# Attention loop: per-head tiles for the turned probabilities, and the turns of heads 2 and 3 run one unit earlier

A Trainium2 kernel in Tile, reviewed for correctness before it was run.

## The reference

~~~python
import numpy as np
import jax
import jax.numpy as jnp
def _softmax(x, axis=-1):
    return jax.nn.softmax(x, axis=axis)
def _gelu(x):
    return jax.nn.gelu(x, approximate=True)
def _silu(x):
    return jax.nn.silu(x)
def _sigmoid(x):
    return jax.nn.sigmoid(x)
def _layernorm(x, axis=-1, eps=1e-05):
    m = jnp.mean(x, axis=axis, keepdims=True)
    v = jnp.var(x, axis=axis, keepdims=True)
    return (x - m) / jnp.sqrt(v + eps)
def _scatter_add(tgt, idx, src, axis=0):
    return tgt.at[idx].add(src)
def _segment_sum(src, seg, n):
    return jax.ops.segment_sum(src, seg, n)
kernel_name = 'mk_flamingo_gated_d1_seqx_r2_4d1db9'
def setup_inputs(seed: int=0):
    np.random.seed(seed)
    _w = jnp.asarray
    def _rec_inputs():
        import jax
        import jax.numpy as jnp
        _rk = jax.random.key(seed)
        x = -0.0002928 + 1 * jax.random.normal(jax.random.fold_in(_rk, 1), (8, 512, 512), jnp.float32)
        _lenS = 512 - jax.random.randint(jax.random.fold_in(_rk, 7), (8,), 0, max(1, 512 // 4) + 1, jnp.int32)
        _lenS2 = 512 - jax.random.randint(jax.random.fold_in(_rk, 8), (8,), 0, max(1, 512 // 4) + 1, jnp.int32)
        _ctx_1024P = jax.random.normal(jax.random.fold_in(_rk, 11), (8, 16, 512), jnp.float32)
        _ctx_1024c = jax.random.dirichlet(jax.random.fold_in(_rk, 511), 0.3 * jnp.ones((16,), jnp.float32), (8, 512))
        _ctx_1024t = jnp.einsum('bsk,bkd->bsd', _ctx_1024c, _ctx_1024P)
        _ctx_1024t = _ctx_1024t * jax.lax.rsqrt(jnp.mean(jnp.square(_ctx_1024t)) + 1e-12) * 0.953939
        ctx_1024 = -1.39393e-06 + 0.999914 * (_ctx_1024t + 0.3 * jax.random.normal(jax.random.fold_in(_rk, 611), (8, 512, 512), jnp.float32))
        _g = jax.random.normal(jax.random.fold_in(_rk, 9001), (2, 1), jnp.float32)
        _g = jnp.sign(_g) * jnp.maximum(jnp.abs(_g), 1.0) + (_g == 0) * 1.0
        g_xattn = _g[0]
        g_ffn = _g[1]
        return (x, ctx_1024, g_xattn, g_ffn)
    x, ctx_1024, g_xattn, g_ffn = _rec_inputs()
    def _L0_xattn_setup():
        import jax, jax.numpy as jnp
        import numpy as np
        import math
        EMBED_DIM = 512
        NUM_HEADS = 16
        HEAD_DIM = EMBED_DIM // NUM_HEADS
        SCALE = math.sqrt(HEAD_DIM)
        key = jax.random.key(seed)
        ks = jax.random.split(key, 12)
        B, S, D = (2, 1024, EMBED_DIM)
        s = 1.0 / math.sqrt(D)
        return {'query': jax.random.normal(ks[0], (B, S, D), jnp.float32), 'key': jax.random.normal(ks[1], (B, S, D), jnp.float32), 'value': jax.random.normal(ks[2], (B, S, D), jnp.float32), 'Wq': jax.random.normal(ks[3], (D, D), jnp.float32) * s, 'bq': jax.random.normal(ks[4], (D,), jnp.float32) * 0.01, 'Wk': jax.random.normal(ks[5], (D, D), jnp.float32) * s, 'bk': jax.random.normal(ks[6], (D,), jnp.float32) * 0.01, 'Wv': jax.random.normal(ks[7], (D, D), jnp.float32) * s, 'bv': jax.random.normal(ks[8], (D,), jnp.float32) * 0.01, 'Wo': jax.random.normal(ks[9], (D, D), jnp.float32) * s, 'bo': jax.random.normal(ks[10], (D,), jnp.float32) * 0.01}
    _L0_xattn_all = _L0_xattn_setup()
    _L0_xattn_in = {k: v for k, v in _L0_xattn_all.items() if k in ('Wq', 'bq', 'Wk', 'bk', 'Wv', 'bv', 'Wo', 'bo')}
    del _L0_xattn_all
    def _L0_ffn_setup():
        import jax, jax.numpy as jnp
        import numpy as np
        import math
        E = 8
        K = 2
        CF = 1.2
        D = 512
        H = 2048
        key = jax.random.key(seed)
        k0, k1, k2, k3 = jax.random.split(key, 4)
        B, T = (8, 1024)
        x_btd = jax.random.normal(k0, (B, T, D), jnp.float32)
        Wr = jax.random.normal(k1, (D, E), jnp.float32) / np.sqrt(D)
        br = jnp.zeros((E,), jnp.float32)
        W1 = jax.random.normal(k2, (E, D, H), jnp.float32) / np.sqrt(D)
        b1 = jnp.zeros((E, H), jnp.float32)
        W2 = jax.random.normal(k3, (E, H, D), jnp.float32) / np.sqrt(H)
        b2 = jnp.zeros((E, D), jnp.float32)
        return dict(x_btd=x_btd, Wr=Wr, br=br, W1=W1, b1=b1, W2=W2, b2=b2)
    _L0_ffn_all = _L0_ffn_setup()
    _L0_ffn_in = {k: v for k, v in _L0_ffn_all.items() if k in ('Wr', 'br', 'W1', 'b1', 'W2', 'b2')}
    del _L0_ffn_all
    return {'x': x, 'ctx_1024': ctx_1024, 'g_xattn': g_xattn, 'g_ffn': g_ffn, 'L0_xattn_Wq': _L0_xattn_in['Wq'], 'L0_xattn_bq': _L0_xattn_in['bq'], 'L0_xattn_Wk': _L0_xattn_in['Wk'], 'L0_xattn_bk': _L0_xattn_in['bk'], 'L0_xattn_Wv': _L0_xattn_in['Wv'], 'L0_xattn_bv': _L0_xattn_in['bv'], 'L0_xattn_Wo': _L0_xattn_in['Wo'], 'L0_xattn_bo': _L0_xattn_in['bo'], 'L0_ffn_Wr': _L0_ffn_in['Wr'], 'L0_ffn_br': _L0_ffn_in['br'], 'L0_ffn_W1': _L0_ffn_in['W1'], 'L0_ffn_b1': _L0_ffn_in['b1'], 'L0_ffn_W2': _L0_ffn_in['W2'], 'L0_ffn_b2': _L0_ffn_in['b2']}
def reference(x, ctx_1024, g_xattn, g_ffn, L0_xattn_Wq, L0_xattn_bq, L0_xattn_Wk, L0_xattn_bk, L0_xattn_Wv, L0_xattn_bv, L0_xattn_Wo, L0_xattn_bo, L0_ffn_Wr, L0_ffn_br, L0_ffn_W1, L0_ffn_b1, L0_ffn_W2, L0_ffn_b2):
    import jax
    import jax.numpy as jnp
    def _L0_xattn_ref(query, key, value, Wq, bq, Wk, bk, Wv, bv, Wo, bo):
        import jax, jax.numpy as jnp
        import numpy as np
        import math
        EMBED_DIM = 512
        NUM_HEADS = 16
        HEAD_DIM = EMBED_DIM // NUM_HEADS
        SCALE = math.sqrt(HEAD_DIM)
        B, S, D = query.shape
        H, Hd = (NUM_HEADS, HEAD_DIM)
        def proj(x, W, b):
            return (x @ W.T + b).reshape(B, S, H, Hd).transpose(0, 2, 1, 3)
        Q = proj(query, Wq, bq)
        K = proj(key, Wk, bk)
        V = proj(value, Wv, bv)
        scores = jnp.einsum('bhqd,bhkd->bhqk', Q, K) / SCALE
        attn = jax.nn.softmax(scores, axis=-1)
        out = jnp.einsum('bhqk,bhkd->bhqd', attn, V)
        out = out.transpose(0, 2, 1, 3).reshape(B, S, D)
        return out @ Wo.T + bo
    def _L0_ffn_ref(x_btd, Wr, br, W1, b1, W2, b2):
        import jax, jax.numpy as jnp
        import numpy as np
        import math
        E = 8
        K = 2
        CF = 1.2
        D = 512
        H = 2048
        B, T, Dm = x_btd.shape
        N = B * T
        x = x_btd.reshape(N, Dm)
        cap = int(math.ceil(CF * N / E))
        probs = jax.nn.softmax(x @ Wr + br, axis=-1)
        gates, ids = jax.lax.top_k(probs, K)
        flat_ids = ids.reshape(-1)
        flat_g = gates.reshape(-1)
        M = N * K
        order = jnp.lexsort((-flat_g, flat_ids))
        s_ids = flat_ids[order]
        s_tok = (order // K).astype(jnp.int32)
        s_g = flat_g[order]
        counts = jnp.bincount(flat_ids, length=E)
        starts = jnp.concatenate([jnp.zeros((1,), counts.dtype), jnp.cumsum(counts)[:-1]])
        rank = jnp.arange(M) - starts[s_ids]
        valid = rank < cap
        pos = jnp.where(valid, s_ids * cap + rank, E * cap)
        disp_tok = jnp.zeros((E * cap + 1,), jnp.int32).at[pos].set(s_tok)[:E * cap]
        disp_g = jnp.zeros((E * cap + 1,), x.dtype).at[pos].set(s_g)[:E * cap]
        xg = x[disp_tok].reshape(E, cap, Dm)
        h = jax.nn.silu(jnp.einsum('ecd,edh->ech', xg, W1) + b1[:, None, :])
        out = jnp.einsum('ech,ehd->ecd', h, W2) + b2[:, None, :]
        gated = out * disp_g.reshape(E, cap, 1)
        y = jnp.zeros((N, Dm), x.dtype).at[disp_tok].add(gated.reshape(E * cap, Dm))
        return y.reshape(B, T, Dm)
    x = x + jnp.tanh(g_xattn[0]) * _L0_xattn_ref(_layernorm(x, axis=-1), ctx_1024, ctx_1024, L0_xattn_Wq, L0_xattn_bq, L0_xattn_Wk, L0_xattn_bk, L0_xattn_Wv, L0_xattn_bv, L0_xattn_Wo, L0_xattn_bo)
    x = x + jnp.tanh(g_ffn[0]) * _L0_ffn_ref(_layernorm(x, axis=-1), L0_ffn_Wr, L0_ffn_br, L0_ffn_W1, L0_ffn_b1, L0_ffn_W2, L0_ffn_b2)
    return x
_drawn_inputs = setup_inputs
def setup_inputs(seed=0):
    import zlib
    import numpy as np
    out = dict(_drawn_inputs(seed))
    spreads = {'L0_ffn_br': (0.0, 0.1), 'L0_ffn_b1': (0.0, 0.376), 'L0_ffn_b2': (0.0, 0.1)}
    factors = {'L0_xattn_bq': 22.62, 'L0_xattn_bk': 64.0, 'L0_xattn_bv': 5.125, 'L0_xattn_bo': 5.907}
    for name, (base, spread) in spreads.items():
        noise = np.random.default_rng([zlib.crc32(name.encode()), seed]).standard_normal(out[name].shape)
        drawn = base * np.exp(spread * noise) if base else spread * noise
        out[name] = jnp.asarray(drawn.astype(out[name].dtype))
    for name, factor in factors.items():
        out[name] = (out[name] * factor).astype(out[name].dtype)
    return out
~~~

## The kernel before

This version deadlocked:

~~~text
DeadlockException: Deadlock detected!
Tile pt_391 (needed by I-392, InstMatmult from kernel.py::195) is waiting for a slot of tag 'pt' (without tag= or offset=, a tile's tag is its name) of pool 'ps_t' (bufs=1); all of that tag's slots are held by pt_378.
Tile pr3_376 (needed by I-377, InstActivation from kernel.py::310) is waiting for a slot of tag 'pr3' (without tag= or offset=, a tile's tag is its name) of pool 'probs' (bufs=2); all of that tag's slots are held by pr3_300, pr3_338.
If the tiles on a line above must be live at the same time, raise bufs= for their tag or give some of them another tag.
  line 1060, in kernel: with tile.TileContext(nc) as tc:
~~~

Parts that the change does not touch are left out, as marked.

~~~python
from contextlib import ExitStack
import concourse.bass as bass
import concourse.tile as tile
from concourse import mybir
from concourse.masks import make_identity
from concourse._compat import with_exitstack
F32 = mybir.dt.float32
BF16 = mybir.dt.bfloat16
I32 = mybir.dt.int32
AF = mybir.ActivationFunctionType
ALU = mybir.AluOpType
AX = mybir.AxisListType
PSUM = bass.MemoryType.PSUM
DRAM = bass.MemoryType.DRAM
P = 128
B, S, D = 8, 512, 512
NH, HD = 16, 32
QH = P // HD
VH = 2
DC = D // P
TT = S // P
NT = B * TT
E, HID = 8, 2048
HC = HID // P
CAP = 615
CH = 308
C2 = 2 * CH
NST = 5
COLS = [min(P, C2 - s * P) for s in range(NST)]
BL = 32
LB = [c // DC for c in COLS]
ROWS = [P, P, P, P, 112]
SPARE = NST * P
EPS = 1e-5
SCALE = 1.0 / float(HD) ** 0.5
BITS = 30
LEVEL = 3
NC = (1 << LEVEL) - 1
NONE = 1024
@with_exitstack
def gated_block(ctx: ExitStack, tc: tile.TileContext, a: dict, out: bass.AP):
    nc = tc.nc
    const = ctx.enter_context(tc.tile_pool(name="const", bufs=1))
    keep = ctx.enter_context(tc.tile_pool(name="keep", bufs=1))
    dram = ctx.enter_context(tc.tile_pool(name="dram", bufs=1, space=DRAM))
    ident = const.tile([P, P], F32, name="ident")
    make_identity(nc, ident)
    nhalf = const.tile([P, 1], F32, name="nhalf")
    nc.gpsimd.memset(nhalf, -0.5)
    def rows_of(ap, n, name):
        t = const.tile([P, n], F32, name=name)
        nc.sync.dma_start(out=t, in_=ap.partition_broadcast(P))
        return t
    logits = keep.tile([P, NT, E], F32, name="logits")
    probs_e = keep.tile([P, NT, E], F32, name="probs_e")
    gate = keep.tile([P, NT, E], F32, name="gate")
    xn_rows = dram.tile([B * S + SPARE, D + E], F32, name="xn_rows")
# ... lines 58 to 61 left out
    br_c = const.tile([P, 1], F32, name="br_c")
    wr = const.tile([P, DC, HD], F32, name="wr")
    for t in (br_c, wr):
        nc.gpsimd.memset(t, 0.0)
    def iota(name, shape, pattern, base=0, per_row=0, dt=F32):
        t = const.tile(shape, dt, name=name)
# ... lines 68 to 80 left out
    behind = const.tile([P, P], BF16, name="behind")
    nc.vector.tensor_tensor(behind, at_r, at_c, ALU.is_ge)
    nc.vector.tensor_scalar(behind, behind, -1.0, None, ALU.mult)
    all_p = const.tile([P, P], BF16, name="all_p")
    nc.gpsimd.memset(all_p, 1.0)
    ones = const.tile([P, NT], F32, name="ones")
    nc.gpsimd.memset(ones, 1.0)
    steps = iota("steps", [P, NC], [[1, NC]], base=1, dt=I32)
    none = const.tile([P, D + E], F32, name="none")
# ... lines 90 to 99 left out
    def choose_max(pool, b):
        mx = pool.tile([P, TT], F32, tag="mx", name="mx")
# ... lines 102 to 108 left out
    def choose_probs(pool, b):
        pr = probs_e[:, b * TT : (b + 1) * TT, :]
        sm = pool.tile([P, TT], F32, tag="sm", name="sm")
# ... lines 112 to 114 left out
        weight = pool.tile([P, TT, E], F32, tag="weight", name="weight")
# ... lines 116 to 119 left out
    def choose_largest(pool, b, k):
        shape = [P, TT, E]
        p = probs_e[:, b * TT : (b + 1) * TT, :]
        if k:
            rest = pool.tile(shape, F32, tag="rest", name="rest")
            nc.vector.scalar_tensor_tensor(rest, chosen[b, 0], -2.0, p, ALU.mult, ALU.add)
            p = rest
        m = pool.tile([P, TT], F32, tag="m", name="m")
        nc.vector.tensor_reduce(m, p, AX.X, ALU.max)
        oh = chosen[b, k] = pool.tile(shape, F32, tag=f"oh{k}", name=f"oh{k}")
# ... lines 130 to 137 left out
    def choose_gates(b):
        oh0, oh1 = chosen.pop((b, 0)), chosen.pop((b, 1))
        g = gate[:, b * TT : (b + 1) * TT, :]
        nc.vector.tensor_tensor(oh0, oh0, oh1, ALU.add)
        nc.vector.tensor_tensor(g, probs_e[:, b * TT : (b + 1) * TT, :], oh0, ALU.mult)
        nc.vector.scalar_tensor_tensor(g, oh0, -1.0, g, ALU.add, ALU.add)
    with ExitStack() as at:
        wts = at.enter_context(tc.tile_pool(name="wts", bufs=1))
        acts = at.enter_context(tc.tile_pool(name="acts", bufs=2))
        probs = at.enter_context(tc.tile_pool(name="probs", bufs=2))
        small = at.enter_context(tc.tile_pool(name="small", bufs=4))
        ps_s = at.enter_context(tc.tile_pool(name="ps_s", bufs=2, space=PSUM))
        ps_t = at.enter_context(tc.tile_pool(name="ps_t", bufs=1, space=PSUM))
        ps_p = at.enter_context(tc.tile_pool(name="ps_p", bufs=1, space=PSUM))
        ps_o = at.enter_context(tc.tile_pool(name="ps_o", bufs=2, space=PSUM))
        x_in, ctx_t, xn_t, q_t, k_t, v_s, o_t = {}, {}, {}, {}, {}, {}, {}
        w = {}
        def load_w(n, first=0, end=D):
            if first == 0:
                w[n] = wts.tile([P, DC, D], F32, name=f"w{n}")
# ... lines 158 to 161 left out
        def load_ctx(b, parts=1):
            ctx_t[b] = acts.tile([P, DC, S], F32, tag="ctx_t", name=f"ctx_t{b}")
# ... lines 164 to 168 left out
        def load_x(b, j, use):
            t = acts.tile([P, D], F32, tag=f"x_{use}", name=f"x_{use}", bufs=2 + 2 * use)
            nc.sync.dma_start(out=t, in_=a["x"][b, j * P : (j + 1) * P, :])
            x_in[use, b, j] = t
        def load_bias(n):
            t = wts.tile([P, DC], F32, name=f"b{n}")
# ... lines 175 to 177 left out
        def norm_stats(key, src):
            mv = small.tile([P, 2], F32, name="mv")
            st = small.tile([P, 6], F32, name="bnst")
            nc.vector.bn_stats(st, src)
            nc.vector.bn_aggr(mv, st)
            rstd = small.tile([P, 1], F32, name="rstd")
# ... lines 184 to 186 left out
        def norm_apply(key):
            src, mv, rstd = stat.pop(key)
            xn = probs.tile([P, D], F32, tag="xn", name="xn", bufs=3)
            nc.vector.tensor_scalar(xn, src, mv[:, 0:1], rstd, ALU.subtract, ALU.mult)
            return xn
        def turned(src):
            pt = ps_t.tile([P, DC, P], F32, tag="pt", name="pt")
            for c in range(DC):
                nc.tensor.transpose(pt[:, c, :], src[:, c * P : (c + 1) * P], ident)
            return pt
        rows_n = {}
        def ln1_stats(b, j):
            norm_stats((1, b, j), x_in.pop((1, b, j)))
        def ln1_apply(b, j):
            rows_n[1, b, j] = norm_apply((1, b, j))
        def ln1_turn(b, j):
            if j == 0:
                xn_t[b] = acts.tile([P, DC, S], F32, tag="xn_t", name=f"xn_t{b}")
            pt = turned(rows_n.pop((1, b, j)))
            nc.scalar.copy(xn_t[b][:, :, j * P : (j + 1) * P], pt)
        def ln2_stats(b, j):
            norm_stats((2, b, j), x_in[2, b, j])
        def ln2_apply(b, j):
            t = b * TT + j
            xn = norm_apply((2, b, j))
            nc.sync.dma_start(out=out[t * P : (t + 1) * P, :], in_=x_in.pop((2, b, j)))
            nc.sync.dma_start(out=xn_rows[t * P : (t + 1) * P, :D], in_=xn)
            rows_n[2, b, j] = xn
        def ln2_turn(b, j):
            if j == 0:
                rows_n[3, b] = probs.tile([P, DC, TT, P], F32, tag="xn2_t", name="xn2_t", bufs=1)
            pt = turned(rows_n.pop((2, b, j)))
            nc.scalar.copy(rows_n[3, b][:, :, j, :], pt)
        def route(b):
            xt = rows_n.pop((3, b))
            pl = ps_t.tile([P, S], F32, tag="pt", name="pl")[:, :P]
            for c in range(DC):
                for j in range(TT):
                    nc.tensor.matmul(
                        pl[j * HD : (j + 1) * HD, :],
                        lhsT=wr[:, c, :],
                        rhs=xt[:, c, j, :],
                        start=(c == 0),
                        stop=(c == DC - 1),
                    )
            lt = small.tile([P, P], F32, name="lt", bufs=1)
            nc.scalar.activation(lt, pl, AF.Identity, bias=br_c)
            rows_n[4, b] = lt
        def route_turn(b):
            pl = ps_t.tile([P, S], F32, tag="pt", name="pl_t")[:, :P]
            nc.tensor.transpose(pl, rows_n.pop((4, b)), ident)
            nc.vector.tensor_copy(
                logits[:, b * TT : (b + 1) * TT, :], pl.rearrange("p (j e) -> p j e", j=TT)[:, :, :E]
            )
        def group(lhs, rhs, ps=None):
            if ps is None:
                ps = ps_p.tile([P, S], F32, tag="pj", name="pj")
            for ic in range(DC):
                nc.tensor.matmul(ps, lhsT=lhs(ic), rhs=rhs(ic), start=(ic == 0), stop=(ic == DC - 1))
            return ps
        def cols(i):
            return slice(i * P, (i + 1) * P)
        def proj_q(b, c, ps=None):
            ps = group(lambda ic: w["q"][:, ic, cols(c)], lambda ic: xn_t[b][:, ic, :], ps)
            q_t[b, c] = acts.tile([P, S], F32, tag="q_t", name="q_t")
            nc.scalar.activation(
                q_t[b, c].rearrange("p (t j q) -> p t q j", t=TT, q=DC),
                ps.rearrange("p (t q j) -> p t q j", t=TT, q=DC),
                AF.Identity,
                bias=bq[:, c : c + 1],
                scale=SCALE,
            )
        def proj_k(b, c, ps=None):
            ps = group(lambda ic: w["k"][:, ic, cols(c)], lambda ic: ctx_t[b][:, ic, :], ps)
            k_t[b, c] = acts.tile([P, S], F32, tag="k_t", name="k_t")
            nc.scalar.activation(
                k_t[b, c].rearrange("p (g c i) -> p c g i", g=DC, c=DC),
                ps.rearrange("p (c g i) -> p c g i", g=DC, c=DC),
                AF.Identity,
                bias=bk[:, c : c + 1],
            )
        def proj_v(b, j, ps=None):
            if j == 0:
                v_s[b] = acts.tile([P, TT, D], F32, tag="v_s", name=f"v_s{b}")
            ps = group(lambda ic: ctx_t[b][:, ic, cols(j)], lambda ic: w["v"][:, ic, :], ps)
            nc.vector.tensor_tensor(v_s[b][:, j, :], ps, bv_b, ALU.add)
        def add_bo(b, j):
            x = x_in[2, b, j]
            nc.gpsimd.tensor_tensor(x, x, bo_b, ALU.add)
        def proj_o(b, j, ps=None):
            x = x_in[2, b, j]
            ps = group(lambda ic: o_t[b][:, ic, cols(j)], lambda ic: w["o"][:, ic, :], ps)
            nc.vector.scalar_tensor_tensor(x, ps, tg_x, x, ALU.mult, ALU.add)
        p_sb, laid_p, p_t, sums, values = {}, {}, {}, {}, {}
        def scores(u):
            b, c, qc = u
            if qc == 0:
                sums[b, c] = small.tile([P, TT, QH], F32, name="sums", bufs=2)
            ps = [ps_s.tile([P, 2, S], F32, tag="s", name="s") for _ in range(2)]
            for i in range(QH):
                r = slice(i * HD, (i + 1) * HD)
                nc.tensor.matmul(
                    ps[i // 2][:, i % 2, :],
                    lhsT=q_t[b, c][r, cols(qc)],
                    rhs=k_t[b, c][r, :],
                    start=True,
                    stop=True,
                )
            nm = small.tile([P, QH], F32, name="nm")
            for i in range(2):
                nc.vector.tensor_reduce(nm[:, 2 * i : 2 * i + 2], ps[i], AX.X, ALU.max, negate=True)
            return ps, nm
        def soften(u, ps, nm):
            b, c, qc = u
            pr = probs.tile([P, DC, VH, P], F32, tag="pr", name="pr")
            for i in range(QH):
                to, of = pr[:, :, i, :] if i < VH else None, ps[i // 2][:, i % 2, :]
                if i < VH:
                    of = of.rearrange("p (g k) -> p g k", g=DC)
                else:
                    p_sb[u, i] = probs.tile([P, S], F32, tag=f"pr{i}", name=f"pr{i}")
                    to = p_sb[u, i].rearrange("p (c g k) -> p g c k", c=DC, g=DC)
                    of = of.rearrange("p (g c k) -> p g c k", c=DC, g=DC)
                nc.scalar.activation(
                    to, of, AF.Exp, bias=nm[:, i : i + 1], accum_out=sums[b, c][:, qc, i : i + 1]
                )
                if i == VH - 1:
                    laid_p[u] = probs.tile([P, DC, VH, P], F32, tag="laid_p", name="laid_p")
                    for g in (0, 2, 1, 3):
                        (nc.sync if g < 2 else nc.scalar).dma_start(
                            out=laid_p[u][g * BL : (g + 1) * BL].rearrange("p q h k -> p (q h k)"),
                            in_=pr[:, g].rearrange("p h k -> p (h k)"),
                        )
        def turn_heads(u):
            p_t[u] = probs.tile([P, QH, TT, P], F32, tag="p_t", name="p_t")
            laid = laid_p.pop(u)
            for i in range(VH):
                nc.vector.transpose(
                    p_t[u][:, i].rearrange("p c (q j) -> p q c j", q=DC),
                    laid[:, :, i].rearrange("p q (c i) -> p q c i", c=DC),
                )
        def turn_head(u, i):
            pt = turned(p_sb.pop((u, i)))
            nc.scalar.copy(
                p_t[u][:, i].rearrange("p c (q j) -> p c q j", q=DC), pt.rearrange("p c (j q) -> p c q j", q=DC)
            )
        def weighted(u):
            b, c, qc = u
            if qc == 0:
                values[b, c] = ps_o.tile([P, S], F32, tag="po", name="po")
            pt = p_t.pop(u)
            for kc in range(TT):
                for i in range(QH):
                    h = QH * c + i
                    nc.tensor.matmul(
                        values[b, c][i * HD : (i + 1) * HD, cols(qc)],
                        lhsT=v_s[b][:, kc, h * HD : (h + 1) * HD],
                        rhs=pt[:, i, kc, :],
                        start=(kc == 0),
                        stop=(kc == TT - 1),
                    )
        def over_sums(b, c):
            rc = small.tile([P, TT, QH], F32, name="rc", bufs=2)
            nc.vector.reciprocal(rc, sums.pop((b, c)))
            wide = small.tile([P, TT, QH, HD], F32, name="wide", bufs=1)
            nc.gpsimd.tensor_copy(wide, rc.unsqueeze(3).to_broadcast([P, TT, QH, HD]))
            return wide
        def divide(b, c, wide):
            if c == 0:
                o_t[b] = acts.tile([P, DC, S], F32, tag="o_t", name=f"o_t{b}")
            pt = ps_t.tile([P, TT, P], F32, tag="pt", name="pt_r")
            for qc in range(TT):
                nc.tensor.transpose(pt[:, qc, :], wide[:, qc, :, :].rearrange("p h d -> p (h d)"), ident)
            over = probs.tile([P, S], F32, tag="over", name="over", bufs=1)
            nc.scalar.copy(
                over.rearrange("p (t q j) -> p t q j", t=TT, q=DC),
                pt.rearrange("p t (j q) -> p t q j", q=DC),
            )
            nc.vector.tensor_tensor(o_t[b][:, c, :], values.pop((b, c)), over, ALU.mult)
        pre, main, more = {}, {}, {}
        def put(table, b, t, f, *args):
            n = b * DC * TT + t
            assert n < B * DC * TT
            table.setdefault(n, []).append((f, *args))
        def put_ln2(b, when, b_at, j, t):
            put(more, b_at, t - 4, add_bo, b, j)
            put(main, b_at, t, proj_o, b, j)
            put(pre, b_at, t + 1, ln2_stats, b, j)
            put(pre, b_at, t + 2, ln2_apply, b, j)
            put(more, b_at, t + 3, ln2_turn, b, j)
            if j == TT - 1:
                put(more, b_at, when[0], route, b)
                put(more, b_at, when[1], route_turn, b)
                put(pre, b_at, when[2], choose_max, small, b)
                put(more, b_at, when[2], choose_exp, b)
                put(pre, b_at, when[3], choose_probs, small, b)
                if len(when) > 4:
                    put(pre, b_at, when[4], choose_largest, small, b, 0)
                    put(pre, b_at, when[5], choose_largest, small, b, 1)
                    put(pre, b_at, when[6], choose_gates, b)
        for b in range(B):
            for c in range(DC):
                t = c * TT
                if b * DC + c + 1 < B * DC:
                    put(main, b, t, proj_q, *divmod(b * DC + c + 1, DC))
                    put(main, b, t + 1, proj_k, *divmod(b * DC + c + 1, DC))
                if b + 1 < B:
                    put(main, b, t + 2, proj_v, b + 1, c)
                    if b:
                        put_ln2(b - 1, (19, 21, 22, 23, 25, 26, 27), b, c, t + 3)
            if b + 1 < B:
                for j, at_t in enumerate(((1, 2, 3), (2, 4, 5), (3, 6, 7), (9, 10, 11))):
                    put(pre, b, at_t[0], ln1_stats, b + 1, j)
                    put(pre, b, at_t[1], ln1_apply, b + 1, j)
                    put(more, b, at_t[2], ln1_turn, b + 1, j)
        for j, t in enumerate((2, 3, 6, 7)):
            put_ln2(B - 2, (11, 13, 14, 15), B - 1, j, t)
        for j in range(TT):
            put(more, B - 1, 12 + j, add_bo, B - 1, j)
        def loads(b, c, qc):
            if (c, qc) == (2, 2) and b + 2 < B:
                load_ctx(b + 2, DC)
            if qc == 0:
                if b + 1 < B and c == 0:
                    for j in range(2, TT):
                        load_x(b + 1, j, 1)
                if b + 2 < B and c == 3:
                    for j in range(2):
                        load_x(b + 2, j, 1)
                if c == DC - 1:
                    for j in range({B - 1: TT, B - 2: 2}.get(b, 1)):
                        load_x(b, j, 2)
                elif b == B - 1 and c == 0:
                    load_x(b - 1, 2, 2)
                    load_x(b - 1, 3, 2)
                elif 0 < b < B - 1:
                    load_x(b - 1, c + 1, 2)
        with tc.manual_schedule():
            bk = load_bias("k")
            bq = load_bias("q")
            load_w("k", 0, P)
            load_ctx(0, DC)
            bv_b = wts.tile([P, D], F32, name="bv_b")
            nc.sync.dma_start(out=bv_b, in_=a["bv"].partition_broadcast(P))
            load_w("v")
            for j in range(TT):
                load_x(0, j, 1)
            load_w("q", 0, P)
            load_w("k", P, D)
            load_w("q", P, D)
            load_ctx(1)
            for j in range(2):
                load_x(1, j, 1)
            load_w("o")
            bo_b = wts.tile([P, D], F32, name="bo_b")
            nc.sync.dma_start(out=bo_b, in_=a["bo"].partition_broadcast(P))
            late_loads()
            nc.gpsimd.tensor_scalar(bq, bq, SCALE, None, ALU.mult)
            def other():
                return ps_o.tile([P, S], F32, tag="po", name="pj_o")
            proj_k(0, 0)
            ln1_stats(0, 0)
            ln1_stats(0, 1)
            ln1_apply(0, 0)
            ln1_stats(0, 2)
            ln1_apply(0, 1)
            proj_v(0, 0, other())
            ln1_stats(0, 3)
            ln1_apply(0, 2)
            proj_v(0, 1)
            ln1_turn(0, 0)
            ln1_apply(0, 3)
            for j in range(1, TT):
                ln1_turn(0, j)
            proj_q(0, 0, other())
            units = [(b, c, qc) for b in range(B) for c in range(DC) for qc in range(TT)]
            soften(units[0], *scores(units[0]))
            proj_v(0, 2)
            proj_v(0, 3, other())
            nc.gpsimd.tensor_scalar(bo_b, bo_b, tg_x, None, ALU.mult)
            last = B - 1
            for n in range(len(units) + 2):
                if n < len(units):
                    loads(*units[n])
                done = units[n - 1] if 0 < n <= len(units) else None
                if done:
                    turn_heads(done)
                nxt = units[n + 1] if n + 1 < len(units) else None
                if nxt:
                    ps, nm = scores(nxt)
                for f, *args in pre.pop(n, ()):
                    f(*args)
                of = units[n - 2] if n > 1 else None
                if of:
                    weighted(of)
                    if of[2] == TT - 1:
                        wide = over_sums(*of[:2])
                if nxt:
                    soften(nxt, ps, nm)
                if done:
                    turn_head(done, 2)
                if n == len(units):
                    choose_largest(small, last - 1, 0)
                    choose_largest(small, last - 1, 1)
                    choose_gates(last - 1)
                for f, *args in main.pop(n, ()):
                    f(*args)
                if done:
                    turn_head(done, 3)
                if of and of[2] == TT - 1:
                    divide(*of[:2], wide)
                for f, *args in more.pop(n, ()):
                    f(*args)
            assert not pre and not main and not more
            banks = [ps_s.tile([P, 2, S], F32, tag="s", name="s_o")[:, 0, :] for _ in range(2)]
            banks.append(ps_p.tile([P, S], F32, tag="pj", name="pj"))
            banks.append(ps_o.tile([P, S], F32, tag="po", name="po"))
            def project(j):
                proj_o(last, j, banks[j])
                ln2_stats(last, j)
                ln2_apply(last, j)
            project(0)
            project(1)
            project(2)
            ln2_turn(last, 0)
            project(3)
            for j in range(1, TT):
                ln2_turn(last, j)
            route(last)
            route_turn(last)
            choose_max(small, last)
            choose_exp(last)
            choose_probs(small, last)
            choose_largest(small, last, 0)
            choose_largest(small, last, 1)
            choose_gates(last)
            nc.scalar.activation(small.tile([P, 1], F32, name="idle"), tg_f, AF.Silu)
    rt = ctx.enter_context(tc.tile_pool(name="rt", bufs=1))
    hot = ctx.enter_context(tc.tile_pool(name="hot", bufs=2))
    wp = ctx.enter_context(tc.tile_pool(name="wp", bufs=1))
    ps_h = ctx.enter_context(tc.tile_pool(name="ps_h", bufs=6, space=PSUM))
    ps_x = ctx.enter_context(tc.tile_pool(name="ps_x", bufs=2, space=PSUM))
    tt, stt, ts = nc.vector.tensor_tensor, nc.vector.scalar_tensor_tensor, nc.vector.tensor_scalar
    tt_g = nc.gpsimd.tensor_tensor
    def rtile(name, shape, dt=F32):
        return rt.tile(shape, dt, name=name)
    b1 = rtile("b1", [P, E * HC])
    nc.sync.dma_start(out=b1, in_=a["b1_t"])
    b2 = rtile("b2", [P, E * DC])
    nc.sync.dma_start(out=b2, in_=a["b2_t"])
    NP = HC // 2
    def sums_of(a11, a12, a21, a22, s1, s2, s4):
        tt_g(s1, a21, a22, ALU.add)
        tt_g(s2, s1, a11, ALU.subtract)
        tt_g(a21, a11, a21, ALU.subtract)
        tt_g(s4, a12, s2, ALU.subtract)
    w1, s1w = {}, {}
    def load_w1(e, i):
        t = wp.tile([P, DC, 2, P], F32, tag="w1", name="w1", bufs=4)
        for g in range(2):
            c0 = (i + g * NP) * P
            nc.sync.dma_start(
                out=t[:, :, g, :], in_=a["W1"][e, :, c0 : c0 + P].rearrange("(c p) h -> p c h", p=P)
            )
        w1[e, i] = t
    def sum_w1(e, i):
        t = w1[e, i]
        s = wp.tile([P, 3, 2, P], F32, tag="s1w", name="s1w", bufs=2)
        sums_of(t[:, 0:2, 0, :], t[:, 2:4, 0, :], t[:, 0:2, 1, :], t[:, 2:4, 1, :], s[:, 0], s[:, 1], s[:, 2])
        s1w[e, i] = s
    w2, s2w = {}, {}
    def load_w2(e, m, k, g, bufs):
        t = wp.tile([P, NP, P], F32, tag=f"w2_{k}{g}", name=f"w2_{k}{g}", bufs=bufs)
        r, c0 = slice(k * NP * P, (k + 1) * NP * P), (m + g * DC // 2) * P
        nc.sync.dma_start(out=t, in_=a["W2"][e, r, c0 : c0 + P].rearrange("(c p) d -> p c d", p=P))
        w2[e, m, k, g] = t
    def sum_w2(e, m):
        a = [w2[e, m, k, g] for g in range(2) for k in range(2)]
        s2w[e, m] = [wp.tile([P, NP, P], F32, tag=f"s2w{i}", name=f"s2w{i}") for i in range(3)]
        for i in range(0, NP, 2):
            sums_of(*(t[:, i : i + 2] for t in (*a, *s2w[e, m])))
    slots = rtile("slots", [P, E, NST], I32)
    found = {}
    def candidates(e):
        thr = hot.tile([P, 1], I32, tag="thr", name="thr", bufs=4)
        nc.vector.memset(thr, 0)
        cand = hot.tile([P, NC], I32, tag="cand", name="cand")
        ts(cand, steps, BITS - LEVEL, None, ALU.logical_shift_left)
        found[e] = (BITS - LEVEL, thr, cand, None)
        count(e)
    def count(e):
        shift, thr, cand, _ = found[e]
        mask = hot.tile([P, NC, NT], BF16, tag="mask", name="mask")
        tt(
            mask,
            gate[:, :, e].unsqueeze(1).to_broadcast([P, NC, NT]),
            cand.bitcast(F32).unsqueeze(2).to_broadcast([P, NC, NT]),
            ALU.is_ge,
        )
        cnt = hot.tile([P, NC], BF16, tag="cnt", name="cnt")
        with nc.allow_low_precision(reason="whole numbers up to 32"):
            nc.vector.tensor_reduce(cnt, mask, AX.X, ALU.add)
        found[e] = (shift, thr, cand, cnt)
    def narrow(e):
        shift, thr, _, cnt = found[e]
        ps = ps_x.tile([P, NC], F32, tag="x", name="cnt_ps")
        nc.tensor.matmul(ps, lhsT=all_p, rhs=cnt, start=True, stop=True)
        if shift:
            ahead = hot.tile([P, NC], I32, tag="ahead", name="ahead")
            ts(ahead, steps, shift - LEVEL, None, ALU.logical_shift_left)
            tt(ahead, ahead, thr.to_broadcast([P, NC]), ALU.bitwise_or)
        reach = hot.tile([P, NC], F32, tag="reach", name="reach")
        part = hot.tile([P, 1], F32, tag="part", name="part")
        ts(reach, ps, float(CAP), None, ALU.is_ge, ALU.add, accum_out=part)
        bits = hot.tile([P, 1], I32, tag="bits", name="bits")
        ts(bits, part, float(1 << shift), None, ALU.mult)
        if shift:
            cand = hot.tile([P, NC], I32, tag="cand", name="cand")
            tt(cand, ahead, bits.to_broadcast([P, NC]), ALU.bitwise_or)
        nxt = hot.tile([P, 1], I32, tag="thr", name="thr", bufs=4)
        found[e] = nxt
        if shift:
            found[e] = (shift - LEVEL, nxt, cand, None)
            count(e)
        tt(nxt, thr, bits, ALU.bitwise_or)
    hi_lo, kept = {}, {}
    def above(e):
        thr = found[e].bitcast(F32)
        kept[e] = hot.tile([P, 2, NT], BF16, tag="kept", name="kept")
        ts(kept[e][:, 0], gate[:, :, e], thr, None, ALU.is_gt)
        ts(kept[e][:, 1], gate[:, :, e], thr, None, ALU.is_equal)
    def places(e):
        k = kept.pop(e)
        flat = k.rearrange("p i u -> p (i u)")
        ps = ps_x.tile([P, 2, 2, NT], F32, tag="x", name="rank_ps")
        nc.tensor.matmul(ps[:, 0].rearrange("p i u -> p (i u)"), lhsT=all_p, rhs=flat, start=True, stop=True)
        nc.tensor.matmul(ps[:, 1].rearrange("p i u -> p (i u)"), lhsT=behind, rhs=flat, start=True, stop=True)
        run = hot.tile([P, 2, NT], F32, tag="run", name="run")
        for i in range(2):
            nc.vector.tensor_tensor_scan(run[:, i], ones, ps[:, 0, i], 0.0, ALU.mult, ALU.add)
        n = hot.tile([P, 2], F32, tag="n", name="n")
# ... lines 628 to 630 left out
        place = hot.tile([P, 2, NT], F32, tag="place", name="place")
# ... lines 632 to 634 left out
        pos = hot.tile([P, NT], I32, tag="pos", name="pos")
        stt(pos, place[:, 0], float(NONE), place[:, 1], ALU.add, ALU.add)
        hl = hi_lo[e] = hot.tile([P, 2, NT], I32, tag="hi_lo", name="hi_lo")
# ... lines 638 to 641 left out
    def one_hot(e, g):
        u0 = g * step
        if g == 0:
            bt = by_tile[e] = hot.tile([P, 3, NT, NST], BF16, tag="by_tile", name="by_tile")
# ... lines 646 to 654 left out
        by_lane[e, g] = hot.tile([P, step, P], BF16, tag="by_lane", name="by_lane")
# ... lines 656 to 661 left out
    def slot_tokens(e, g):
        u0 = g * step
        if g == 0:
            slot_ps[e] = ps_h.tile([P, 3, NST], F32, tag="ps", name="slot_ps")
        bt, bl, ps = by_tile[e], by_lane.pop((e, g)), slot_ps[e]
        for j in range(step):
            nc.tensor.matmul(
# ... lines 669 to 674 left out
        if g == 3:
            at = hot.tile([P, 3, NST], F32, tag="at", name="at")
            nc.vector.tensor_copy(at, ps)
            tok = hot.tile([P, NST], F32, tag="tok", name="tok")
# ... lines 679 to 685 left out
    def gather(e):
        xg[e] = []
        for s in range(NST):
            t = ex.tile([P, D + E], F32, tag="xg", name="xg", bufs=NST)
# ... lines 690 to 697 left out
    def lay_in(e, s):
        t = laid[e, s] = ex.tile([P, D], F32, tag="laid", name="laid", bufs=3)
        for g in range(DC):
            nc.sync.dma_start(out=t[g * BL : (g + 1) * BL, :], in_=xg[e][s][:, g * P : (g + 1) * P])
    def turn_laid(e, s):
        if s == 0:
            xg_t[e] = ex.tile([P, DC, C2 + DC * 2], F32, tag="xg_t", name="xg_t")
            gates[e] = ex.tile([P, NST], F32, tag="gates", name="gates", bufs=2)
        t = laid.pop((e, s)).rearrange("p (q i c) -> p c q i", q=DC, c=DC)
        if LB[s] == BL:
            to = xg_t[e][:, :, s * P : (s + 1) * P].rearrange("p c (q j) -> p c q j", q=DC)
# ... lines 709 to 714 left out
    def lay_out(e, s):
        t = ex.tile([P, D], F32, tag="laid", name="laid", bufs=3)
# ... lines 717 to 724 left out
        rows_out[e, s] = ex.tile([P, D], F32, tag="eo", name="eo", bufs=3)
# ... lines 726 to 738 left out
    def put_laid(e, s):
        m = ROWS[s]
        eo = rows_out.pop((e, s))
        nc.scalar.activation(eo[:m, :], eo[:m, :], AF.Copy, scale=gates[e][:m, s : s + 1])
        put(e, s, eo, slots[:, e, :])
    def turn(e, s):
        if s == 0:
            xg_t[e] = ex.tile([P, DC, C2 + DC * 2], F32, tag="xg_t", name="xg_t")
            gates[e] = ex.tile([P, NST], F32, tag="gates", name="gates", bufs=2)
        t, m = xg[e][s], COLS[s]
        pt = ps_x.tile([P, DC, P], F32, tag="x", name="pt_x")
        rows = t[:m, :D].rearrange("p (i c) -> p c i", c=DC)
        for c in range(DC):
            nc.tensor.transpose(pt[:, c, :m], rows[:, c], ident[:m, :m])
        to = xg_t[e][:, :, s * P : s * P + m].rearrange("p c (q j) -> p c q j", q=DC)
        (nc.scalar.copy if e == 0 and s == 3 else nc.vector.tensor_copy)(
            to, pt[:, :, :m].rearrange("p c (j q) -> p c q j", q=DC)
        )
        m = ROWS[s]
# ... lines 758 to 763 left out
    def sum_x(e):
        x = xg_t[e]
        t = tg[e] = ex.tile([P, 3, 2, CH], F32, tag="tg", name="tg")
        sums_t(x[:, 0:2, lhalf], x[:, 0:2, rhalf], x[:, 2:4, lhalf], x[:, 2:4, rhalf], t[:, 0], t[:, 1], t[:, 2])
    def product(lhs, rhs, ps=None, middle=None):
        onto = ps is not None
        if not onto:
            ps = ps_h.tile([P, CH], F32, tag="ps", name="ps")
        n = len(lhs)
        for k in range(n):
            if middle and k == n // 2:
# ... lines 775 to 784 left out
    def temp(name, bufs=2):
        return ex.tile([P, CH], F32, tag=name, name=name, bufs=bufs)
    def up(e, i, hook):
        w, s, x = w1.pop((e, i)), s1w.pop((e, i)), xg_t[e]
        k0, k1 = range(2), range(2, 4)
        if i == 0:
            h[e] = {}
        hh = h[e]
        def silu(q, g, src):
            hh[q, i] = ex.tile([P, CH], F32, tag=f"h{q}_{i}", name=f"h{q}_{i}")
# ... lines 795 to 837 left out
    def sum_h(e, i):
        hh = h[e]
        for q in ("t1", "t2", "t4"):
            hh[q, i] = ex.tile([P, CH], F32, tag=f"h{q}_{i}", name=f"h{q}_{i}")
        sums_t(*(hh[q, i] for q in ("11", "12", "21", "22", "t1", "t2", "t4")))
    def down(e, m, hook):
        hh = h[e]
        if m == 0:
            o = o_t[e] = ex.tile([P, DC, NST * P], F32, tag="o_t", name="o_t")
            nc.gpsimd.memset(o[:, :, C2 : 4 * P + ROWS[-1]], 0.0)
        o = o_t[e]
        bias = [b2[:, e * DC + j : e * DC + j + 1] for j in (m, m + DC // 2)]
        s1, s2, s4 = s2w.pop((e, m))
        blocks = {key: w2.pop((e, m, *key)) for key in ((0, 0), (1, 0), (0, 1), (1, 1))}
        nxt = (e, 1) if m == 0 else (e + 1, 0)
        more = nxt[0] < E
        done = []
        def middle():
            hook(len(done) - 0.5)
        def prod(lhs, q, ps=None, part=middle):
            ps = product([lhs[:, i, :] for i in range(NP)], [hh[q, i] for i in range(NP)], ps, part)
            done.append(q)
            return ps
        def load(k, g, bufs):
# ... lines 862 to 902 left out
    def put_rows(e, s):
        m = ROWS[s]
        pt = ps_x.tile([P, D], F32, tag="x", name="pt_o")
        for c in range(DC):
            nc.tensor.transpose(pt[:m, c * P : (c + 1) * P], o_t[e][:, c, s * P : s * P + m], ident)
        eo = ex.tile([P, D], F32, tag="eo", name="eo", bufs=3)
        nc.scalar.activation(
            eo[:m, :].rearrange("p (g c i) -> p c g i", g=DC, c=DC),
            pt[:m, :].rearrange("p (c g i) -> p c g i", g=DC, c=DC),
            AF.Copy,
            scale=last_gates[:m, s : s + 1],
# ... lines 914 to 928 left out
    with tc.manual_schedule():
# ... lines 930 to 934 left out
        ex = ctx.enter_context(tc.tile_pool(name="ex", bufs=1))
# ... lines 936 to 946 left out
        idle = ps_h.tile([P, P], F32, tag="ps", name="idle")
# ... lines 948 to 965 left out
        def route_on():
            if left:
                left.pop(0)()
        for e in range(E):
            def in_up(i, n):
# ... lines 971 to 1027 left out
def kernel(**inputs):
# ... lines 1029 to 1054 left out
    aps = {
        k.removeprefix("in_"): nc.dram_tensor(k, v.shape, mybir.dt.from_np(v.dtype), kind="ExternalInput").ap()
        for k, v in arrays.items()
    }
    out = nc.dram_tensor("out_x", (B * S + SPARE, D), F32, kind="ExternalOutput").ap()
# ... lines 1060 to 1064 left out
~~~

## The change

The attention loop is software-pipelined: unit n+1 is scored and softened while older units are transposed and multiplied by the values. The change gives each head its own turned-probability tile (`p_t0` to `p_t3`) in place of one four-head tile. Heads 2 and 3 can then be turned on TensorE in the iteration after their softmax, while heads 0 and 1 keep an extra iteration for the SBUF-to-SBUF DMA. The earlier turn frees `pr2` and `pr3` before the next softmax needs their slots, which removes the reported cycle.

~~~diff
--- before.py
+++ after.py
@@ -317,32 +317,32 @@
                             out=laid_p[u][g * BL : (g + 1) * BL].rearrange("p q h k -> p (q h k)"),
                             in_=pr[:, g].rearrange("p h k -> p (h k)"),
                         )
         def turn_heads(u):
-            p_t[u] = probs.tile([P, QH, TT, P], F32, tag="p_t", name="p_t")
             laid = laid_p.pop(u)
             for i in range(VH):
+                p_t[u, i] = probs.tile([P, TT, P], F32, tag=f"p_t{i}", name=f"p_t{i}")
                 nc.vector.transpose(
-                    p_t[u][:, i].rearrange("p c (q j) -> p q c j", q=DC),
+                    p_t[u, i].rearrange("p c (q j) -> p q c j", q=DC),
                     laid[:, :, i].rearrange("p q (c i) -> p q c i", c=DC),
                 )
         def turn_head(u, i):
             pt = turned(p_sb.pop((u, i)))
+            p_t[u, i] = probs.tile([P, TT, P], F32, tag=f"p_t{i}", name=f"p_t{i}")
             nc.scalar.copy(
-                p_t[u][:, i].rearrange("p c (q j) -> p c q j", q=DC), pt.rearrange("p c (j q) -> p c q j", q=DC)
+                p_t[u, i].rearrange("p c (q j) -> p c q j", q=DC), pt.rearrange("p c (j q) -> p c q j", q=DC)
             )
         def weighted(u):
             b, c, qc = u
             if qc == 0:
                 values[b, c] = ps_o.tile([P, S], F32, tag="po", name="po")
-            pt = p_t.pop(u)
             for kc in range(TT):
                 for i in range(QH):
                     h = QH * c + i
                     nc.tensor.matmul(
                         values[b, c][i * HD : (i + 1) * HD, cols(qc)],
                         lhsT=v_s[b][:, kc, h * HD : (h + 1) * HD],
-                        rhs=pt[:, i, kc, :],
+                        rhs=p_t[u, i][:, kc, :],
                         start=(kc == 0),
                         stop=(kc == TT - 1),
                     )
         def over_sums(b, c):
@@ -482,18 +482,18 @@
                     if of[2] == TT - 1:
                         wide = over_sums(*of[:2])
                 if nxt:
                     soften(nxt, ps, nm)
-                if done:
-                    turn_head(done, 2)
+                if n < len(units):
+                    turn_head(units[n], 2)
                 if n == len(units):
                     choose_largest(small, last - 1, 0)
                     choose_largest(small, last - 1, 1)
                     choose_gates(last - 1)
                 for f, *args in main.pop(n, ()):
                     f(*args)
-                if done:
-                    turn_head(done, 3)
+                if n < len(units):
+                    turn_head(units[n], 3)
                 if of and of[2] == TT - 1:
                     divide(*of[:2], wide)
                 for f, *args in more.pop(n, ()):
                     f(*args)
~~~

## The check

The check is the build for the chip, then a run in the instruction-level simulator with its race detector on. The run must end, and the outputs must be finite and agree with the reference within bounds. The ways it can end:

A. it passes
B. a data race: two accesses to the same memory (SBUF, PSUM or DRAM) that nothing orders, a PSUM bank conflict among them
C. a semaphore race: a wait that different increments can meet, or an increment or clear that is not ordered with a wait and can change what the wait sees
D. deadlock or hang: instructions wait on each other for ever, whether the build finds the cycle, the simulator stops, or the run times out
E. NaN or inf turns up in an output or on the way
F. wrong values: finite, but they differ from the reference by more than the check allows
G. a read of memory that was never written or still holds another tile's data, or an access out of bounds
H. the build refuses the kernel: no space, an operand or instruction that the hardware rules do not allow, or a check of the builder such as low-precision accumulation
I. the chip stops the program with an error

## The review, before the run

**Reported cycle.** Before the change, `soften(n+1)` wanted a third `pr3` while units n-1 and n held both slots. Unit n-1's `pr3` was freed by `turn_head(done, 3)`. Its transposes needed the single `pt` bank, and that bank was waiting for a ScalarE copy queued behind the same `soften`.

Now `turn_head(units[n], 3)` runs in iteration n. When `soften(n+1)` writes `pr3`, the tile of unit n-1 was last read in iteration n-1, so only unit n is live. The same holds for `pr2`. Iteration 1 is where the old version stopped. There, `soften(u2)` takes the slot of u0, which was turned in iteration 0.

The test for the rest is this: with each engine in code order, no cycle exists if a tile's predecessor in its slot has its last access earlier in the code.

**New tags, two slots each.**
- `p_t0`/`p_t1` of unit n-1 are written at the top of iteration n. Unit n-2 is still live, and unit n-3 was consumed by `weighted` in iteration n-1. Two are live.
- `p_t2`/`p_t3` of unit n are written after `weighted(n-2)` in iteration n. Only n-1 is live beside it. This place deserves the least trust: if `turn_head` stood above `weighted`, three tiles would be needed. As written, `weighted(of)` comes first.
- Removing `p_t.pop(u)` leaves only Python references. Release follows a tile's accessors, and `q_t`, `k_t` and `v_s` rotate without pops in the same way.

**Other slots under the lag.**
- `pt` (one bank): each of `turned`, `divide`, `route` and `route_turn` issues its reader before the next `pt` is written.
- `laid_p`: unit n+1 reuses the slot of n-1, which `turn_heads(done)` reads at the top of iteration n.
- `pr`: its DMAs are issued inside the same `soften`.
- `s`: the pair of unit n is read by `soften(n)` in iteration n-1, before `scores(n+1)`.
- `sums` of group m is released at n=4m+5. Group m+2 first writes at 4m+7.
- `po` of group m is released at 4m+5, and the next one is written at 4m+6.
- `v_s[b+1]` is first written at 16b+2. `v_s[b-1]` is last read at 16b+1.
- `ctx_t[b+2]` loads at 16b+10, after `proj_k(b,3)` at 16b+9.
- `o_t[b-1]` is complete at 16b+1, before its first `proj_o` at 16b+2 or later.

**Ends of the loop.** At n=0, `turn_head(units[0], …)` finds `p_sb` from the preamble. At n=127 unit 127 is turned, having been softened at 126. At n=128, of the turns only `turn_heads(127)` runs. At n=129 `weighted(127)` finds all four keys. No key is missing or popped twice.

**Layout.**
- `q_t` stores query q·32+j at column 4j+q. `k_t` stores key c·128+g·32+i at column g·128+c·32+i.
- The DMA sends row 4j+q, group g to partition g·32+j, free index q. The 32×32 transpose then gives `p_t[g*32+i, c, q*32+j]`, which is natural key and query order.
- Heads 2 and 3 restore key order in `p_sb` and query order in the copy out of `pt`. All four heads match `v_s[b][:, kc, …]`.
- Each new tile is `[P, TT, P]`, with the same strides as the old `[:, i]` slice. It is fully written before it is read.

**Space and PSUM.** `p_t` used 8 KiB × 2. It is now 4 × 2 KiB × 2, the same 16 KiB. The phase totals roughly 200 KiB by count, under the usable figure in the Trainium skill's SBUF page, and the change does not alter it. PSUM stays at 4+1+1+2 = 8 banks. The four interleaved accumulation groups in `weighted` lie in separate 32-partition quadrants. By the skill's PSUM page, `start` in one does not clear the bits of another.

**Races.** Every changed access goes through pool tiles, so Tile orders both slot reuse and data. No manual semaphore is touched.

**Remaining doubt.** The old version never ran past iteration 1, so later iterations and the omitted second-phase lines rest on code that this build has not exercised.

A 87%, B 1%, C 1%, D 5%, E 1%, F 2%, G 1%, H 2%, I 0%.

Forecast: A

## The result

The version passed the check.

## Why

**The cycle in the earlier version.** In iteration n=1 the code order was `soften(nxt, ps, nm)` for unit 2, then `turn_head(done, 2)` and `turn_head(done, 3)` for unit 0. Units 0 and 1 held both `pr3` slots, the first from the preamble and the second from n=0.

The numbers fit this trip. After pr3_376 and I-377 come pt_378, four transposes and a copy (379 to 383). Next comes `proj_k`, the only `main` entry at n=1: a PSUM tile, four matmuls, `k_t` and an activation (384 to 390). Then come pt_391 and I-392.

So I-377 waited for the last read of unit 0's `pr3`, which is the transposes starting at I-392. I-392 waited for pt_378. That tile waited for its `nc.scalar.copy`, which stands behind I-377 on ScalarE.

**What breaks the cycle.** `turn_head(units[n], 3)` now runs in iteration n. When `soften(n+1)` writes `pr3` in iteration n, unit n-1 was turned in iteration n-1. Its transposes stand earlier in code, so only unit n is live. `pr2` follows the same count.

**`p_t2` and `p_t3`.** They are written for unit n after `weighted(of)`, which consumes unit n-2 in the same iteration. Units n-1 and n fill two slots.

Placing both turns above `weighted` would close a new cycle by count (not run):
- Head 2's copy would wait for unit n-2's tile, which `weighted` on TensorE releases.
- Head 3's transposes, ahead of `weighted` on TensorE, would wait for the one `pt` slot that this copy frees.

**`p_t0` and `p_t1`.** They are written for unit n-1 at the top of iteration n. Unit n-3 was consumed by `weighted` in iteration n-1, which leaves n-2 and n-1 live.

**Keys and ends.** `if n < len(units)` covers units 0 to 127. Unit 0 was softened in the preamble and unit 127 at n=126. Keeping `if done:` with `units[n]` would have indexed past the list at n=128. Keeping the creation of `p_t[u]` in `turn_heads` would have made `turn_head` look up a key that appears one iteration later.

**Data order.** `weighted` reads `p_t[u, i][:, kc, :]`. Heads 0 and 1 are written in iteration n+1, heads 2 and 3 in iteration n, and all four are read in iteration n+2. Each write fills the whole tile, and the access patterns are those of the old `[:, i]` slice. The agreement with the reference confirms the layout end to end.

**Space.** One four-head tile of 8 KiB per partition became four tiles of 2 KiB. With two slots each, both forms take 16 KiB.

**What stays open.** The run does not separate the two parts of the change. By count, one four-head tile first written in `turn_head(units[n], 2)` would also have at most two units live at once; this was not run. Raising `bufs` for `pr3` was not run either. The lines left out are vouched for only by the pass.

## On a chip

The Trainium skill's ScalarE page measures `exp` on the chip as up to 165 ULP off for inputs in [1,2), and the kernel chooses experts and capacity cut-offs by comparing values computed from `exp` results. Nothing shown says whether the simulator uses the same tables, so a near tie in the routing could fall the other way on a chip. No chip run or timing is shown.

## The review in hindsight

The forecast was right. The deciding step was to list, for each tag, which units are live when the next write comes. For `pr3` it found that "the tile of unit n-1 was last read in iteration n-1, so only unit n is live". It then made the same count for the new `p_t2` and `p_t3`, whose count of two depends on `weighted(of)` standing first.

Its test, that a predecessor's last access must come earlier in code, is stricter than needed. The old error shows this. In n=1 the write of `pr2` also stood before its releasing `turn_head(done, 2)`, yet the message lists `pr3` and `pt` but not `pr2`: head 2's transposes could run on TensorE while ScalarE waited.

For the same reason the warning "if `turn_head` stood above `weighted`, three tiles would be needed" is a correct count but not yet a deadlock. The cycle needs both turns above `weighted`, joined through the single `pt` slot.

The review placed the old stop in iteration 1 without counting the instruction numbers. They support it exactly.

## What to carry to other kernels

When a pipeline stage moves to another iteration, recount the live tiles of every tag it reads and every tag it writes: the move that frees one tag can crowd another. A wait for a slot that is released later in code is not by itself a deadlock. One way it becomes one is that the release needs a second scarce slot whose own release is queued behind the waiter on the same engine, as `pr3`, the one `pt` slot and ScalarE were here. Check the guards and dictionary keys at the first and last trips as well.
